# Vision transformer block: patch embedding, tree-path attention, dequantised feed-forward, norms

A Trainium2 kernel in raw Bass, and a series of changes to it. Each change is traced through the code, then its result is given.

The kernel embeds 32 images as 37 tokens of width 256, then walks 11 tiles of three images (111 rows, 74 in the last) through attention, output product, two norms, a feed-forward with dequantised weights and a final norm. Each engine runs its own program of `slot(t)` calls, written out for the first and last slots and looped with `Fori` for slots 4 to 8 (4 to 7 on SP); one slot works on up to six neighbouring tiles at different stages. SP loads and stores, PE multiplies and transposes into PSUM, ScalarE does tanh, exponentials and copies, VectorE the products and normalisations, and Pool the constants, the bias split and the inverse roots. Counting semaphores order every hand-over between engines: a compute producer adds one per tile or step, a DMA adds 16, and the consumer waits for the tile's count. Buffers such as `bank_turn`, `res` and `patches` are reused, so waits must also hold a writer back until the last reader is done.

## The inputs

The reference program's inputs, by name, type and shape:

~~~text
x: float32 [32, 3, 96, 96]
L0_tok_W: float32 [256, 768]
L0_tok_b: float32 [256]
L0_tok_cls_token: float32 [1, 1, 256]
L0_tok_pos_embedding: float32 [1, 37, 256]
L0_attn_Wp: float32 [256, 40]
L0_attn_bp: float32 [40]
L0_attn_Wv: float32 [256, 256]
L0_attn_Wo: float32 [256, 256]
L0_ffn_ln_gamma: float32 [256]
L0_ffn_ln_beta: float32 [256]
L0_ffn_fc1_q: int32 [256, 1024]
L0_ffn_fc1_scales: float32 [2, 1024]
L0_ffn_fc1_bias: float32 [1024]
L0_ffn_fc2_q: int32 [1024, 256]
L0_ffn_fc2_scales: float32 [8, 256]
L0_ffn_fc2_bias: float32 [256]
~~~

## The kernel

This version passes the check below.

~~~python
from contextlib import ExitStack
import concourse.bass as bass
from concourse import mybir
ALU = mybir.AluOpType
ACT = mybir.ActivationFunctionType
F32 = mybir.dt.float32
BF16 = mybir.dt.bfloat16
I32 = mybir.dt.int32
EPS = 1e-5
MASKED = -1e4
ZERO_POINT = 128.0
def vit_block(nc, x, tok_W, tok_b, cls_token, pos, Wp, bp, Wv, Wo, ln_gamma, ln_beta,
              fc1_q, fc1_scales, fc1_bias, fc2_q, fc2_scales, fc2_bias, out):
    B, C, IMG, _ = x.shape
    D, PATCH_DIM = tok_W.shape
    T = pos.shape[1]
    NP = T - 1
    PATCH = 16
    GRID = IMG // PATCH
    KT = PATCH_DIM // 128
    E2 = D // 128
    HALF = B // 2
    HR = HALF * GRID
    HD = Wp.shape[1]
    H = 8
    DEPTH = HD // H
    DH = D // H
    NTOK = B * T
    IT = 3
    R = IT * T
    TILES = -(-B // IT)
    CI = 8
    CHUNKS = B // CI
    CP, CT = CI * NP, CI * T
    F = fc1_q.shape[1]
    FB = F // 128
    FQ = FB // 2
    G1, G2 = fc1_scales.shape[0], fc2_scales.shape[0]
    BR = HD // 4
    UROWS = HD * T
    PARTS = 3
    HALF_AT = 64
    def images(t):
        return min(IT, B - t * IT) if isinstance(t, int) else IT
    def rows(t):
        return images(t) * T
    def there(t):
        return not isinstance(t, int) or 0 <= t < TILES
    def counts(n):
        return not isinstance(n, int) or n > 0
    with ExitStack() as ctx:
        def sb(name, shape, dt=F32):
            return ctx.enter_context(nc.sbuf_tensor(name, shape, dt))
        def ps(name, shape):
            return ctx.enter_context(nc.psum_tensor(name, shape, F32))
        def sem(name):
            return ctx.enter_context(nc.semaphore(name))
        bank_bc = ps("bank_bc", [128, 2, 512])
        bank_cd = ps("bank_cd", [128, 2, 512])
        bank_ctx, bank_turn = bank_cd[:, 0, :], bank_cd[:, 1, :]
        bank_y = ps("bank_y", [128, 512])
        bank_z = ps("bank_z", [128, 512])
        bank_v = ps("bank_v", [128, 512])
        bank_o = ps("bank_o", [128, 512])
        ident = sb("ident", [128, 128])
        x_rows_all = sb("x_rows", [128, 2 * C * PATCH * IMG])
        x_rows = x_rows_all[0:HR, :].rearrange("p (n k) -> p n k", n=2 * C)
        xT = sb("xT", [128, KT, B * NP])
        w_rows = sb("w_rows", [128, E2, PATCH_DIM])
        wT = sb("wT", [128, KT, D])
        pos_rows = sb("pos_rows", [T, D])
        N_VEC = 4 * E2
        vec_rows = sb("vec_rows", [N_VEC, 128])
        vec_cols = sb("vec_cols", [128, N_VEC])
        tokb_col, cls_col, gamma_col, beta_col = (vec_cols[:, i * E2:(i + 1) * E2] for i in range(4))
        posb = sb("posb", [128, E2, T])
        hT = sb("hT", [128, E2, NTOK])
        hT_proj = sb("hT_proj", [128, E2, R])
        hT_res = sb("hT_res", [128, E2, R])
        wvp = sb("wvp", [128, E2, D + HD])
        wp_dh = sb("wp_dh", [128, E2, HD])
        bp_half = sb("bp_half", [HD, 1])
        bp_row = sb("bp_row", [1, HD])
        bp_row_dh = sb("bp_row_dh", [1, HD])
        ones_row = sb("ones_row", [1, 128])
        path_f = sb("path_f", [HD, CT])
        path_rest = sb("path_rest", [HD, CT])
        path_parts = sb("path_parts", [HD, 2, PARTS, CT], BF16)
        q_parts = sb("q_parts", [128, UROWS], BF16)
        pick = sb("pick", [128, NTOK], BF16)
        path_k = sb("path_k", [128, HD])
        agree = sb("agree", [128, HD, T])
        causal = sb("causal", [128, T])
        own_image = sb("own_image", [128, IT])
        horner = sb("horner", [128, 2, H * T])
        sim = sb("sim", [128, H, T])
        probs = sb("probs", [128, H, IT, T])
        v_ones = sb("v_ones", [128, H, DH + 1])
        recip = sb("recip", [128, H])
        ctx_rows = sb("ctx_rows", [128, D])
        ctxT = sb("ctxT", [128, E2, R])
        wo = sb("wo", [128, E2, D])
        stats = sb("stats", [128, 6])
        mv = sb("mv", [128, 2])
        small = sb("small", [128, 4])
        rstd = sb("rstd", [128, 2])
        minus_half = sb("minus_half", [128, 1])
        eps_col = sb("eps_col", [128, 1])
        assert TILES * D <= 2 * PATCH * IMG
        patches = sb("patches", [128, 2 * PATCH * IMG])
        x_pat = patches[0:HR, :].rearrange("p (n g k) -> p n g k", n=2, g=GRID)
        h2 = patches[:, 0:TILES * D].rearrange("p (t d) -> p t d", t=TILES)
        n2 = sb("n2", [128, D])
        hnT = sb("hnT", [128, E2, NTOK])
        q1 = sb("q1", [128, G1, F], I32)
        q2 = sb("q2", [128, G2, D], I32)
        s1 = sb("s1", [128, G1, F])
        s2 = sb("s2", [128, G2, D])
        w1 = sb("w1", [128, G1, F])
        w2 = sb("w2", [128, G2, D])
        BIAS = 32 * PARTS
        bias_f, bias_rest = (w.rearrange("p g n -> p (g n)")[0:BIAS, 0:F + D] for w in (w1, w2))
        bias_mid = sb("bias_mid", [BIAS, F + D], BF16)
        bias_parts = sb("bias_parts", [BIAS, F + D], BF16)
        ones_bf = sb("ones_bf", [BIAS, 128], BF16)
        half_bf = sb("half_bf", [BIAS, 128], BF16)
        th = sb("th", [128, 2, FQ, R])
        act2 = sb("act2", [128, FB, R])
        res = sb("res", [128, D])
        fstats = sb("fstats", [128, 6])
        fmv = sb("fmv", [128, 2])
        fvar = sb("fvar", [128, 1])
        frstd = sb("frstd", [128, 1])
        fin = sb("fin", [128, D])
        path_dram = nc.dram_tensor("path_dram", (2, PARTS, HALF, HD, T), BF16, kind="Internal").ap()
        w_in = sem("w_in")
        x_in = [sem(f"x_in{i}") for i in range(2 * C)]
        par_in = sem("par_in")
        mats_in = sem("mats_in")
        q_in = sem("q_in")
        bias_in = sem("bias_in")
        consts = sem("consts")
        bias_step = sem("bias_step")
        colwise = sem("colwise")
        wT_psum = sem("wT_psum")
        wT_ready = sem("wT_ready")
        pos_psum = sem("pos_psum")
        posb_step = sem("posb_step")
        x_pat_ready = sem("x_pat_ready")
        xT_psum = sem("xT_psum")
        xT_dve = sem("xT_dve")
        xT_act = sem("xT_act")
        tok_psum = sem("tok_psum")
        hT_ready = sem("hT_ready")
        cls_ready = sem("cls_ready")
        path_psum = sem("path_psum")
        path_f_ready = sem("path_f_ready")
        path_hi_ready = sem("path_hi_ready")
        split_step = sem("split_step")
        path_out = sem("path_out")
        q_parts_in = sem("q_parts_in")
        s2_ready = sem("s2_ready")
        dequant = sem("dequant")
        hT_proj_in = sem("hT_proj_in")
        hT_res_in = sem("hT_res_in")
        proj_done = sem("proj_done")
        bcA_done = sem("bcA_done")
        bcB_done = sem("bcB_done")
        path_k_ready = sem("path_k_ready")
        v_ready = sem("v_ready")
        uA_done = sem("uA_done")
        uB_done = sem("uB_done")
        gA_done = sem("gA_done")
        gB_done = sem("gB_done")
        g0_done = sem("g0_done")
        horner_step = sem("horner_step")
        sim_ready = sem("sim_ready")
        probs_ready = sem("probs_ready")
        pv_done = sem("pv_done")
        recip_done = sem("recip_done")
        ctx_ready = sem("ctx_ready")
        ctxT_psum = sem("ctxT_psum")
        ctxT_ready = sem("ctxT_ready")
        wo_done = sem("wo_done")
        mv_ready = sem("mv_ready")
        rstd_step = sem("rstd_step")
        rstd_ready = sem("rstd_ready")
        h2_ready = sem("h2_ready")
        n2_ready = sem("n2_ready")
        n2T_psum = sem("n2T_psum")
        hnT_ready = sem("hnT_ready")
        y_psum = sem("y_psum")
        th_ready = sem("th_ready")
        act_ready = sem("act_ready")
        z_psum = sem("z_psum")
        res_ready = sem("res_ready")
        fmv_ready = sem("fmv_ready")
        frstd_step = sem("frstd_step")
        frstd_ready = sem("frstd_ready")
        fin_ready = sem("fin_ready")
        stored = sem("stored")
        N_CONST = 21
        N_PAR, N_MATS, N_Q = 7, 2, 4
        LOOP = range(4, TILES - 2)
        out_flat = out.rearrange("b t d -> (b t) d")
        def image_rows(ap, n):
            return ap.rearrange("p (b t) -> p b t", t=n)
        def spread(ap, n):
            return ap.rearrange("p (o t) -> p o t", o=1).broadcast_to([ap.shape[0], n, ap.shape[1]])
        block = ctx.enter_context(nc.Block())
        @block.sync
        def _(sp):
            sp.dma_start(w_rows[:], tok_W.rearrange("(e p) k -> p e k", p=128)).then_inc(w_in, 16)
            for half in range(2):
                for c in range(C):
                    n = half * C + c
                    src = x[half * HALF:(half + 1) * HALF, c].rearrange("b (g i) w -> b g (i w)", i=PATCH)
                    sp.dma_start(x_rows[:, n, :], src).then_inc(x_in[n], 16)
            sp.dma_start(wvp[:, :, 0:D], Wv.rearrange("(e p) n -> p e n", p=128)).then_inc(mats_in, 16)
            sp.dma_start(wo[:], Wo.rearrange("(e p) n -> p e n", p=128)).then_inc(mats_in, 16)
            sp.wait_ge(bias_step, 1)
            for part in range(PARTS):
                p = 32 * part
                sp.dma_start(bias_f[p:p + 1, 0:F], fc1_bias.rearrange("(o n) -> o n", o=1)).then_inc(bias_in, 16)
                sp.dma_start(bias_f[p:p + 1, F:F + D], fc2_bias.rearrange("(o n) -> o n", o=1)).then_inc(bias_in, 16)
            def paths_out(c):
                half, first = divmod(c * CI, HALF)
                for part in range(PARTS):
                    if part == 0:
                        sp.wait_ge(path_hi_ready, c + 1)
                    else:
                        sp.wait_ge(split_step, 3 * c + part + 1)
                    sp.dma_start(path_dram[half, part, first:first + CI].rearrange("b r t -> r b t"),
                                 image_rows(path_parts[:, c % 2, part, :], T)).then_inc(path_out, 16)
            def paths_in(half):
                sp.wait_ge(path_out, 16 * PARTS * (half + 1) * CHUNKS // 2)
                sp.dma_start(q_parts[half * HALF_AT:half * HALF_AT + PARTS * HALF, :],
                             path_dram[half].rearrange("n b r t -> (n b) (r t)")).then_inc(q_parts_in, 16)
            def load_proj(t):
                if counts(t):
                    sp.wait_ge(proj_done, t)
                sp.dma_start(hT_proj[:, :, 0:rows(t)],
                             hT[:, :, bass.ds(t * R, rows(t))]).then_inc(hT_proj_in, 16)
            def load_res(t):
                if counts(t):
                    sp.wait_ge(wo_done, t)
                sp.dma_start(hT_res[:, :, 0:rows(t)],
                             hT[:, :, bass.ds(t * R, rows(t))]).then_inc(hT_res_in, 16)
            def store(t):
                n = rows(t)
                sp.wait_ge(fin_ready, t + 1)
                sp.dma_start(out_flat[bass.ds(t * R, n), :], fin[0:n, :]).then_inc(stored, 16)
            def slot(t):
                if there(t + 2):
                    load_proj(t + 2)
                if there(t):
                    load_res(t)
                if there(t - 4):
                    store(t - 4)
            sp.wait_ge(hT_ready, E2)
            sp.wait_ge(cls_ready, E2)
            load_proj(0)
            load_res(0)
            sp.wait_ge(consts, N_CONST)
            paths_out(0)
            paths_out(1)
            paths_in(0)
            load_proj(1)
            sp.dma_start(q1[:], fc1_q.rearrange("(g p) n -> p g n", p=128)).then_inc(q_in, 16)
            sp.dma_start(s1[:], fc1_scales.rearrange("(o g) n -> o g n", o=1).broadcast_to([128, G1, F])).then_inc(q_in, 16)
            sp.dma_start(q2[:], fc2_q.rearrange("(g p) n -> p g n", p=128)).then_inc(q_in, 16)
            sp.dma_start(s2[:], fc2_scales.rearrange("(o g) n -> o g n", o=1).broadcast_to([128, G2, D])).then_inc(q_in, 16)
            paths_out(2)
            sp.wait_ge(hT_ready, E2 * CHUNKS // 2)
            load_proj(2)
            paths_out(3)
            paths_in(1)
            sp.wait_ge(hT_ready, E2 * CHUNKS)
            for t in range(1, LOOP.start):
                slot(t)
            with sp.Fori(LOOP.start, LOOP.stop - 1) as t:
                slot(t)
            for t in range(LOOP.stop - 1, TILES + 4):
                slot(t)
            sp.wait_ge(stored, 16 * TILES)
        @block.gpsimd
        def _(pool):
            def const(ins):
                ins.then_inc(consts, 1)
            const(pool.memset(ident[:], 1.0))
            pool.wait_ge(consts, 1)
            const(pool.affine_select(out=ident[:], in_=ident[:], compare_op=ALU.is_equal, fill=0.0, base=0,
                                     pattern=[[-1, 128]], channel_multiplier=1))
            const(pool.memset(q_parts[:], 0.0))
            const(pool.memset(pick[:], 0.0))
            pool.wait_ge(consts, 4)
            for part in range(PARTS):
                for half in range(2):
                    some = image_rows(pick[half * HALF_AT:(half + 1) * HALF_AT, half * HALF * T:(half + 1) * HALF * T], T)
                    const(pool.affine_select(out=some, in_=some, compare_op=ALU.not_equal, fill=1.0,
                                             base=part * HALF, pattern=[[1, HALF], [0, T]], channel_multiplier=-1))
                pool.wait_ge(consts, 6 + 2 * part)
            const(pool.memset(minus_half[:], -0.5))
            const(pool.memset(eps_col[:], EPS))
            const(pool.memset(ones_row[:], 1.0))
            const(pool.memset(v_ones[:], 1.0))
            const(pool.memset(own_image[:], 0.0))
            pool.wait_ge(consts, 15)
            const(pool.affine_select(out=own_image[:], in_=own_image[:], compare_op=ALU.is_ge, fill=MASKED, base=0,
                                     pattern=[[-T, IT]], channel_multiplier=1))
            pool.wait_ge(consts, 16)
            const(pool.affine_select(out=own_image[:], in_=own_image[:], compare_op=ALU.is_ge, fill=MASKED,
                                     base=T - 1, pattern=[[T, IT]], channel_multiplier=-1))
            const(pool.memset(causal[:], 0.5))
            pool.wait_ge(consts, 18)
            for b in reversed(range(IT)):
                const(pool.affine_select(out=causal[0:T * (b + 1)], in_=causal[0:T * (b + 1)], compare_op=ALU.is_ge,
                                         fill=MASKED, base=T * b, pattern=[[1, T]], channel_multiplier=-1))
                pool.wait_ge(consts, 18 + IT - b)
            def bias_step_done(ins):
                ins.then_inc(bias_step, 1)
            bias_step_done(pool.memset(bias_f, 0.0))
            bias_step_done(pool.memset(ones_bf[:], 1.0))
            bias_step_done(pool.memset(half_bf[:], 0.5))
            def bias_split():
                pool.wait_ge(bias_in, 2 * PARTS * 16)
                bias_step_done(pool.tensor_copy(bias_parts[:], bias_f))
                pool.wait_ge(bias_step, 4)
                bias_step_done(pool.tensor_tensor(bias_rest, bias_f, bias_parts[:], ALU.subtract))
                pool.wait_ge(bias_step, 5)
                bias_step_done(pool.tensor_copy(bias_mid[:], bias_rest))
                pool.wait_ge(bias_step, 6)
                bias_step_done(pool.tensor_copy(bias_parts[32:64], bias_mid[32:64]))
                pool.wait_ge(bias_step, 7)
                bias_step_done(pool.tensor_tensor(bias_parts[64:96], bias_rest[64:96], bias_mid[64:96], ALU.subtract))
                pool.wait_ge(bias_step, 8)
            def last_agreement(t):
                n = rows(t)
                pool.wait_ge(uB_done, t + 1)
                pool.tensor_tensor(agree[0:n, 4 * H:5 * H, :], agree[0:n, 4 * H:5 * H, :],
                                   spread(causal[0:n, :], H), ALU.add).then_inc(g0_done, 1)
            def norms(t):
                n = rows(t)
                pool.wait_ge(mv_ready, t + 1)
                steps = ((small[0:n, 0:1], mv[0:n, 1:2], eps_col[0:n], ALU.add),
                         (rstd[0:n, 0:1], small[0:n, 0:1], minus_half[0:n], ALU.pow),
                         (small[0:n, 1:2], rstd[0:n, 0:1], rstd[0:n, 0:1], ALU.mult),
                         (small[0:n, 2:3], small[0:n, 1:2], mv[0:n, 1:2], ALU.mult),
                         (small[0:n, 3:4], small[0:n, 2:3], eps_col[0:n], ALU.add))
                for i, (dst, a, b, op) in enumerate(steps):
                    pool.tensor_tensor(dst, a, b, op).then_inc(rstd_step, 1)
                    pool.wait_ge(rstd_step, len(steps) * t + i + 1)
                pool.tensor_tensor(rstd[0:n, 1:2], small[0:n, 3:4], minus_half[0:n], ALU.pow).then_inc(rstd_ready, 1)
            def final_norm(t):
                n = rows(t)
                pool.wait_ge(fmv_ready, t + 1)
                pool.tensor_tensor(fvar[0:n], fmv[0:n, 1:2], eps_col[0:n], ALU.add).then_inc(frstd_step, 1)
                pool.wait_ge(frstd_step, t + 1)
                pool.tensor_tensor(frstd[0:n], fvar[0:n], minus_half[0:n], ALU.pow).then_inc(frstd_ready, 1)
            def slot(t):
                if there(t):
                    last_agreement(t)
                if there(t - 2):
                    norms(t - 2)
                if there(t - 4):
                    final_norm(t - 4)
            bias_split()
            for t in range(LOOP.start):
                slot(t)
            with pool.Fori(LOOP.start, LOOP.stop) as t:
                slot(t)
            for t in range(LOOP.stop, TILES + 4):
                slot(t)
        @block.tensor
        def _(pe):
            mm = pe.matmul
            pe.wait_ge(consts, 2)
            pe.wait_ge(w_in, 16)
            for j, bank in enumerate((bank_y, bank_z, bank_v)):
                for k in (2 * j, 2 * j + 1):
                    for e in range(E2):
                        at = (k % 2) * D + e * 128
                        last = pe.transpose(bank[:, at:at + 128], w_rows[:, e, k * 128:(k + 1) * 128], ident[:])
                last.then_inc(wT_psum, 1)
            def turn_block(n):
                pe.wait_ge(x_pat_ready, n + 1)
                for ih, banks in enumerate((bank_bc, bank_cd)):
                    if n > 0:
                        pe.wait_ge(xT_act if ih else xT_dve, n)
                    for g in range(GRID):
                        last = pe.transpose(banks[:, g // 3, (g % 3) * HR:(g % 3 + 1) * HR],
                                            x_pat[:, n % 2, g, ih * 128:(ih + 1) * 128], ident[0:HR, 0:HR])
                    last.then_inc(xT_psum, 1)
            def project(c):
                for e, bank in enumerate((bank_y, bank_z)):
                    if c > 0:
                        pe.wait_ge(hT_ready, E2 * (c - 1) + e + 1)
                    for k in range(KT):
                        last = mm(bank[:, 0:CP], wT[:, k, e * 128:(e + 1) * 128], xT[:, k, c * CP:(c + 1) * CP],
                                  start=(k == 0), stop=(k == KT - 1))
                    last.then_inc(tok_psum, 1)
            def project_paths(c):
                pe.wait_ge(hT_ready, E2 * (c + 1))
                if c > 0:
                    pe.wait_ge(path_f_ready, c)
                for e in range(E2):
                    last = mm(bank_o[0:HD, 0:CT], wvp[:, e, D:D + HD], hT[:, e, c * CT:(c + 1) * CT],
                              start=(e == 0), stop=(e == E2 - 1))
                last.then_inc(path_psum, 1)
            def values_and_paths(t):
                n = rows(t)
                pe.wait_ge(hT_proj_in, 16 * (t + 1))
                if counts(t):
                    pe.wait_ge(v_ready, t)
                    pe.wait_ge(path_k_ready, t)
                mm(bank_v[0:n, 0:D + HD], hT_proj[:, 0, 0:n], wvp[:, 0, :], start=True, stop=False)
                mm(bank_v[0:n, 0:D + HD], hT_proj[:, 1, 0:n], wvp[:, 1, :], start=False, stop=False)
                mm(bank_v[0:n, D:D + HD], ones_row[:, 0:n], bp_row_dh[:], start=False, stop=True).then_inc(proj_done, 1)
            def broadcast_paths(t, second, first_half=False):
                n = rows(t)
                k = PARTS * HALF if first_half else HALF_AT + PARTS * HALF
                if second:
                    pe.wait_ge(uA_done, t + 1)
                elif counts(t):
                    pe.wait_ge(uB_done, t)
                for j in range(2):
                    at = (2 * second + j) * BR * T
                    last = mm(bank_bc[0:n, j, 0:BR * T], pick[0:k, bass.ds(t * R, n)], q_parts[0:k, at:at + BR * T],
                              start=True, stop=True)
                last.then_inc(bcB_done if second else bcA_done, 1)
            def weigh(t):
                n = rows(t)
                pe.wait_ge(probs_ready, t + 1)
                pe.wait_ge(v_ready, t + 1)
                if counts(t):
                    pe.wait_ge(ctx_ready, t)
                for h in range(H):
                    last = mm(bank_ctx[0:n, h * (DH + 1):(h + 1) * (DH + 1)],
                              probs[0:n, h, 0:images(t), :].rearrange("p b q -> p (b q)"), v_ones[0:n, h, :],
                              start=True, stop=True)
                last.then_inc(pv_done, 1)
            def turn_ctx(t):
                n = rows(t)
                pe.wait_ge(ctx_ready, t + 1)
                if counts(t):
                    pe.wait_ge(ctxT_ready, t)
                if counts(t - 1):
                    pe.wait_ge(hnT_ready, t - 1)
                for e in range(E2):
                    last = pe.transpose(bank_turn[:, e * R:e * R + n], ctx_rows[0:n, e * 128:(e + 1) * 128],
                                        ident[0:n, 0:n])
                last.then_inc(ctxT_psum, 1)
            def output_product(t):
                n = rows(t)
                pe.wait_ge(ctxT_ready, t + 1)
                pe.wait_ge(hT_res_in, 16 * (t + 1))
                if counts(t):
                    pe.wait_ge(h2_ready, t)
                else:
                    pe.wait_ge(path_f_ready, CHUNKS)
                mm(bank_o[0:n, 0:D], ctxT[:, 0, 0:n], wo[:, 0, :], start=True, stop=False)
                mm(bank_o[0:n, 0:D], ctxT[:, 1, 0:n], wo[:, 1, :], start=False, stop=False)
                mm(bank_o[0:n, 0:128], hT_res[:, 0, 0:n], ident[:], start=False, stop=False)
                mm(bank_o[0:n, 128:D], hT_res[:, 1, 0:n], ident[:], start=False, stop=True).then_inc(wo_done, 1)
            def turn_normed(t):
                n = rows(t)
                pe.wait_ge(n2_ready, t + 1)
                if counts(t):
                    pe.wait_ge(hnT_ready, t)
                if not there(t + 1):
                    pe.wait_ge(ctxT_ready, t + 1)
                for e in range(E2):
                    last = pe.transpose(bank_turn[:, (E2 + e) * R:(E2 + e) * R + n], n2[0:n, e * 128:(e + 1) * 128],
                                        ident[0:n, 0:n])
                last.then_inc(n2T_psum, 1)
            def hidden(t, q):
                n = rows(t)
                if q == 0:
                    pe.wait_ge(hnT_ready, t + 1)
                if counts(2 * t + q):
                    pe.wait_ge(act_ready, 2 * t + q)
                for i in range(FQ):
                    f = q * FQ + i
                    for e in range(E2):
                        mm(bank_y[:, i * R:i * R + n], w1[:, e, f * 128:(f + 1) * 128],
                           hnT[:, e, bass.ds(t * R, n)], start=(e == 0), stop=False)
                    last = mm(bank_y[:, i * R:i * R + n], bias_parts[:, f * 128:(f + 1) * 128], ones_bf[:, 0:n],
                              start=False, stop=True)
                last.then_inc(y_psum, 1)
            def feed_forward_output(t):
                n = rows(t)
                if counts(t):
                    pe.wait_ge(res_ready, t)
                for f in range(FB):
                    if f % FQ == 0:
                        pe.wait_ge(act_ready, 2 * t + f // FQ + 1)
                    mm(bank_z[0:n, 0:D], act2[:, f, 0:n], w2[:, f, :], start=(f == 0), stop=False)
                mm(bank_z[0:n, 0:D], half_bf[:, 0:n], bias_parts[:, F:F + D], start=False, stop=True).then_inc(z_psum, 1)
            def slot(t, first_half=False):
                if there(t):
                    broadcast_paths(t, 1, first_half)
                if there(t - 3):
                    hidden(t - 3, 0)
                if there(t - 1):
                    weigh(t - 1)
                if there(t - 3):
                    hidden(t - 3, 1)
                if there(t - 1):
                    turn_ctx(t - 1)
                if there(t - 2):
                    turn_normed(t - 2)
                if there(t + 1):
                    values_and_paths(t + 1)
                if there(t - 3):
                    feed_forward_output(t - 3)
                if there(t + 1):
                    broadcast_paths(t + 1, 0, first_half)
                if there(t - 1):
                    output_product(t - 1)
            turn_block(0)
            turn_block(1)
            pe.wait_ge(par_in, 16 * N_PAR)
            for e in range(E2):
                pe.transpose(bank_o[:, e * T:(e + 1) * T], pos_rows[:, e * 128:(e + 1) * 128], ident[0:T, 0:T])
            pe.transpose(bank_o[:, E2 * T:E2 * T + N_VEC], vec_rows[:], ident[0:N_VEC, 0:N_VEC]).then_inc(pos_psum, 1)
            pe.wait_ge(colwise, 1)
            pe.transpose(bank_o[0:HD, E2 * T + N_VEC:E2 * T + N_VEC + 1], bp_row_dh[:], ident[0:1, 0:1]).then_inc(pos_psum, 1)
            turn_block(2)
            pe.wait_ge(wT_ready, 3)
            pe.wait_ge(xT_dve, C)
            pe.wait_ge(xT_act, C)
            project(0)
            project(1)
            pe.wait_ge(cls_ready, E2)
            pe.wait_ge(colwise, 3)
            project_paths(0)
            turn_block(3)
            project_paths(1)
            turn_block(4)
            turn_block(5)
            pe.wait_ge(mats_in, 16 * N_MATS)
            pe.wait_ge(consts, N_CONST)
            pe.wait_ge(xT_dve, 2 * C)
            pe.wait_ge(q_parts_in, 16)
            slot(-1, first_half=True)
            pe.wait_ge(xT_act, 2 * C)
            project(2)
            slot(0, first_half=True)
            project_paths(2)
            project(3)
            project_paths(3)
            slot(1, first_half=True)
            slot(2, first_half=True)
            pe.wait_ge(dequant, 2)
            pe.wait_ge(bias_step, 8)
            slot(3, first_half=True)
            pe.wait_ge(q_parts_in, 32)
            with pe.Fori(LOOP.start, LOOP.stop) as t:
                slot(t)
            for t in range(LOOP.stop, TILES + 3):
                slot(t)
        @block.scalar
        def _(act):
            for dst, src in (
                (pos_rows[:], pos.rearrange("o t d -> (o t) d")),
                (vec_rows[0:E2], tok_b.rearrange("(e p) -> e p", p=128)),
                (vec_rows[E2:2 * E2], cls_token.rearrange("o q (e p) -> (o q e) p", p=128)),
                (vec_rows[2 * E2:3 * E2], ln_gamma.rearrange("(e p) -> e p", p=128)),
                (vec_rows[3 * E2:4 * E2], ln_beta.rearrange("(e p) -> e p", p=128)),
                (bp_row[:], bp.rearrange("(o n) -> o n", o=1)),
                (wp_dh[:], Wp.rearrange("(e p) n -> p e n", p=128)),
            ):
                act.dma_start(dst, src).then_inc(par_in, 16)
            act.preload_act_table(ACT.Exp)
            def x_columns(n):
                act.wait_ge(xT_psum, 2 * n + 2)
                half, c = divmod(n, C)
                dst = xT[:, 2 * c + 1, half * HR * GRID:(half + 1) * HR * GRID].rearrange("p (r a g) -> p a g r", a=2, g=3)
                src = bank_cd[:, :, 0:3 * HR].rearrange("p a (g r) -> p a g r", g=3)
                act.activation(dst, src, ACT.Copy).then_inc(xT_act, 1)
            def paths(c):
                act.wait_ge(path_psum, c + 1)
                if c > 0:
                    act.wait_ge(split_step, 3 * c - 2)
                act.activation(path_f[:], bank_o[0:HD, 0:CT], ACT.Tanh, scale=0.5, bias=bp_half[:]).then_inc(path_f_ready, 1)
                act.wait_ge(path_f_ready, c + 1)
                if c >= 2:
                    act.wait_ge(path_out, 16 * PARTS * (c - 1))
                act.activation(path_parts[:, c % 2, 0, :], path_f[:], ACT.Copy, scale=0.5).then_inc(path_hi_ready, 1)
            def own_paths(t):
                n = rows(t)
                act.wait_ge(proj_done, t + 1)
                if counts(t):
                    act.wait_ge(uB_done, t)
                act.activation(path_k[0:n, :], bank_v[0:n, D:D + HD], ACT.Tanh, scale=0.5).then_inc(path_k_ready, 1)
            def agreements(t):
                n = rows(t)
                act.wait_ge(uA_done, t + 1)
                act.activation(agree[0:n, H:2 * BR, :], agree[0:n, H:2 * BR, :], ACT.Copy, bias=0.5).then_inc(gA_done, 1)
                act.wait_ge(uB_done, t + 1)
                act.activation(agree[0:n, 2 * BR:4 * H, :], agree[0:n, 2 * BR:4 * H, :], ACT.Copy,
                               bias=0.5).then_inc(gB_done, 1)
            def values(t):
                n = rows(t)
                act.wait_ge(proj_done, t + 1)
                if counts(t):
                    act.wait_ge(pv_done, t)
                act.activation(v_ones[0:n, :, 0:DH], bank_v[0:n, 0:D].rearrange("p (h d) -> p h d", h=H),
                               ACT.Copy).then_inc(v_ready, 1)
            def exponentials(t):
                n = rows(t)
                act.wait_ge(sim_ready, t + 1)
                if counts(t):
                    act.wait_ge(pv_done, t)
                for b in range(images(t)):
                    last = act.activation(probs[0:n, :, b, :], sim[0:n], ACT.Exp, scale=1.0 / DEPTH,
                                          bias=own_image[0:n, b:b + 1])
                last.then_inc(probs_ready, 1)
            def ctx_columns(t):
                n = rows(t)
                act.wait_ge(ctxT_psum, t + 1)
                if counts(t):
                    act.wait_ge(n2T_psum, t)
                    act.wait_ge(wo_done, t)
                act.activation(ctxT[:, :, 0:n], bank_turn[:, 0:E2 * R].rearrange("p (e r) -> p e r", e=E2)[:, :, 0:n],
                               ACT.Copy).then_inc(ctxT_ready, 1)
            def normed_columns(t):
                n = rows(t)
                act.wait_ge(n2T_psum, t + 1)
                for e in range(E2):
                    last = act.activation(hnT[:, e, bass.ds(t * R, n)], bank_turn[:, (E2 + e) * R:(E2 + e) * R + n], ACT.Identity,
                                          scale=gamma_col[:, e:e + 1], bias=beta_col[:, e:e + 1])
                last.then_inc(hnT_ready, 1)
            def half_tanh(t, q):
                n = rows(t)
                act.wait_ge(y_psum, 2 * t + q + 1)
                act.activation(th[:, q, :, 0:n], bank_y[:, 0:FQ * R].rearrange("p (f n) -> p f n", f=FQ)[:, :, 0:n],
                               ACT.Tanh, scale=0.5).then_inc(th_ready, 1)
            def slot(t):
                if there(t):
                    agreements(t)
                if there(t - 3):
                    half_tanh(t - 3, 0)
                if there(t):
                    values(t)
                    exponentials(t)
                if there(t - 3):
                    half_tanh(t - 3, 1)
                if there(t - 1):
                    ctx_columns(t - 1)
                if there(t - 2):
                    normed_columns(t - 2)
                if there(t + 1):
                    own_paths(t + 1)
            x_columns(0)
            x_columns(1)
            x_columns(2)
            act.wait_ge(colwise, 3)
            paths(0)
            x_columns(3)
            paths(1)
            x_columns(4)
            x_columns(5)
            act.wait_ge(consts, N_CONST)
            slot(-1)
            slot(0)
            paths(2)
            paths(3)
            slot(1)
            act.wait_ge(q_in, 16 * N_Q)
            act.activation(s2[:], s2[:], ACT.Copy, scale=0.25).then_inc(s2_ready, 1)
            slot(2)
            slot(3)
            with act.Fori(LOOP.start, LOOP.stop) as t:
                slot(t)
            for t in range(LOOP.stop, TILES + 3):
                slot(t)
        @block.vector
        def _(dve):
            tt, ts, stt = dve.tensor_tensor, dve.tensor_scalar, dve.scalar_tensor_tensor
            for j, bank in enumerate((bank_y, bank_z, bank_v)):
                dve.wait_ge(wT_psum, j + 1)
                dve.tensor_copy(wT[:, 2 * j:2 * j + 2, :], bank[:].rearrange("p (k d) -> p k d", k=2)).then_inc(wT_ready, 1)
            def by_patch(n):
                dve.wait_ge(x_in[n], 16)
                if n >= 2:
                    dve.wait_ge(xT_psum, 2 * n - 2)
                dve.tensor_copy(x_pat[:, n % 2].rearrange("p g (i j) -> p g i j", i=PATCH),
                                x_rows[:, n, :].rearrange("p (i g j) -> p g i j", i=PATCH, g=GRID)).then_inc(x_pat_ready, 1)
            def x_columns(n):
                dve.wait_ge(xT_psum, 2 * n + 1)
                half, c = divmod(n, C)
                dst = xT[:, 2 * c, half * HR * GRID:(half + 1) * HR * GRID].rearrange("p (r a g) -> p a g r", a=2, g=3)
                src = bank_bc[:, :, 0:3 * HR].rearrange("p a (g r) -> p a g r", g=3)
                dve.tensor_copy(dst, src).then_inc(xT_dve, 1)
            def tokens(c):
                for e, bank in enumerate((bank_y, bank_z)):
                    dve.wait_ge(tok_psum, E2 * c + e + 1)
                    tt(image_rows(hT[:, e, c * CT:(c + 1) * CT], T)[:, :, 1:T], image_rows(bank[:, 0:CP], NP),
                       spread(posb[:, e, 1:T], CI), ALU.add).then_inc(hT_ready, 1)
            def split_paths(c):
                dve.wait_ge(path_hi_ready, c + 1)
                if c > 0:
                    dve.wait_ge(split_step, 3 * c)
                stt(out=path_rest[:], in0=path_f[:], scalar=0.5, in1=path_parts[:, c % 2, 0, :], op0=ALU.mult,
                    op1=ALU.subtract).then_inc(split_step, 1)
                dve.wait_ge(split_step, 3 * c + 1)
                dve.tensor_copy(path_parts[:, c % 2, 1, :], path_rest[:]).then_inc(split_step, 1)
                dve.wait_ge(split_step, 3 * c + 2)
                tt(path_parts[:, c % 2, 2, :], path_rest[:], path_parts[:, c % 2, 1, :], ALU.subtract).then_inc(split_step, 1)
            def products(t, second):
                n = rows(t)
                if second:
                    dve.wait_ge(bcB_done, t + 1)
                else:
                    dve.wait_ge(bcA_done, t + 1)
                    dve.wait_ge(path_k_ready, t + 1)
                r = slice(second * 2 * BR, (second + 1) * 2 * BR)
                tt(agree[0:n, r, :].rearrange("p (k r) q -> p k r q", k=2),
                   bank_bc[0:n, :, 0:BR * T].rearrange("p k (r q) -> p k r q", q=T),
                   path_k[0:n, r].rearrange("p (k r o) -> p k r o", k=2, o=1).broadcast_to([n, 2, BR, T]),
                   ALU.mult).then_inc(uB_done if second else uA_done, 1)
            def similarities(t):
                n = rows(t)
                def depth(j):
                    return agree[0:n, j * H:(j + 1) * H, :].rearrange("p h q -> p (h q)")
                def part(i):
                    return horner[0:n, i, :]
                dve.wait_ge(gA_done, t + 1)
                stt(out=part(0), in0=depth(0), scalar=1.5, in1=depth(1), op0=ALU.add, op1=ALU.mult).then_inc(horner_step, 1)
                dve.wait_ge(gB_done, t + 1)
                dve.wait_ge(horner_step, 3 * t + 1)
                stt(out=part(1), in0=part(0), scalar=1.0, in1=depth(2), op0=ALU.add, op1=ALU.mult).then_inc(horner_step, 1)
                dve.wait_ge(horner_step, 3 * t + 2)
                stt(out=part(0), in0=part(1), scalar=1.0, in1=depth(3), op0=ALU.add, op1=ALU.mult).then_inc(horner_step, 1)
                dve.wait_ge(g0_done, t + 1)
                dve.wait_ge(horner_step, 3 * t + 3)
                if counts(t):
                    dve.wait_ge(probs_ready, t)
                stt(out=sim[0:n].rearrange("p h q -> p (h q)"), in0=part(0), scalar=1.0, in1=depth(4), op0=ALU.add,
                    op1=ALU.mult).then_inc(sim_ready, 1)
            def normalise_ctx(t):
                n = rows(t)
                weighted = bank_ctx[0:n, 0:H * (DH + 1)].rearrange("p (h d) -> p h d", h=H)
                dve.wait_ge(pv_done, t + 1)
                dve.reciprocal(recip[0:n, :], weighted[:, :, DH]).then_inc(recip_done, 1)
                dve.wait_ge(recip_done, t + 1)
                if counts(t):
                    dve.wait_ge(ctxT_psum, t)
                tt(ctx_rows[0:n, :].rearrange("p (h d) -> p h d", h=H), weighted[:, :, 0:DH],
                   recip[0:n, :].rearrange("p (h o) -> p h o", o=1).broadcast_to([n, H, DH]), ALU.mult).then_inc(ctx_ready, 1)
            def measure(t):
                n = rows(t)
                dve.wait_ge(wo_done, t + 1)
                dve.bn_stats(stats[0:n, :], bank_o[0:n, 0:D])
                dve.drain()
                dve.bn_aggr(mv[0:n, :], stats[0:n, :]).then_inc(mv_ready, 1)
            def normalise(t):
                n = rows(t)
                dve.wait_ge(rstd_ready, t + 1)
                row = h2[0:n, bass.ds(t, 1), :].rearrange("p o d -> p (o d)")
                ts(row, bank_o[0:n, 0:D], mv[0:n, 0:1], rstd[0:n, 0:1], ALU.subtract, ALU.mult).then_inc(h2_ready, 1)
                dve.wait_ge(h2_ready, t + 1)
                if counts(t):
                    dve.wait_ge(n2T_psum, t)
                ts(n2[0:n, :], row, rstd[0:n, 1:2], None, ALU.mult).then_inc(n2_ready, 1)
            def silu(t, q):
                n = rows(t)
                dve.wait_ge(th_ready, 2 * t + q + 1)
                if counts(t):
                    dve.wait_ge(z_psum, t)
                stt(out=act2[:, q * FQ:(q + 1) * FQ, 0:n], in0=th[:, q, :, 0:n], scalar=1.0,
                    in1=bank_y[:, 0:FQ * R].rearrange("p (f n) -> p f n", f=FQ)[:, :, 0:n], op0=ALU.add,
                    op1=ALU.mult).then_inc(act_ready, 1)
            def residual(t):
                n = rows(t)
                dve.wait_ge(z_psum, t + 1)
                if counts(t):
                    dve.wait_ge(fin_ready, t)
                row = h2[0:n, bass.ds(t, 1), :].rearrange("p o d -> p (o d)")
                stt(out=res[0:n, :], in0=row, scalar=2.0, in1=bank_z[0:n, 0:D], op0=ALU.mult,
                    op1=ALU.add).then_inc(res_ready, 1)
                dve.wait_ge(res_ready, t + 1)
                dve.bn_stats(fstats[0:n, :], res[0:n, :])
                dve.drain()
                dve.bn_aggr(fmv[0:n, :], fstats[0:n, :]).then_inc(fmv_ready, 1)
            def final(t):
                n = rows(t)
                dve.wait_ge(frstd_ready, t + 1)
                if counts(t):
                    dve.wait_ge(stored, 16 * t)
                ts(fin[0:n, :], res[0:n, :], fmv[0:n, 0:1], frstd[0:n, 0:1], ALU.subtract, ALU.mult).then_inc(fin_ready, 1)
            def slot(t):
                if there(t):
                    products(t, 1)
                if there(t - 2):
                    measure(t - 2)
                if there(t):
                    similarities(t)
                if there(t - 3):
                    silu(t - 3, 0)
                if there(t - 1):
                    normalise_ctx(t - 1)
                if there(t - 2):
                    normalise(t - 2)
                if there(t - 4):
                    residual(t - 4)
                if there(t - 3):
                    silu(t - 3, 1)
                if there(t - 4):
                    final(t - 4)
                if there(t + 1):
                    products(t + 1, 0)
            by_patch(0)
            by_patch(1)
            x_columns(0)
            by_patch(2)
            x_columns(1)
            dve.wait_ge(par_in, 16 * N_PAR)
            for j in range(DEPTH):
                d = DEPTH - 1 - j
                dve.tensor_copy(bp_row_dh[:, j * H:(j + 1) * H], bp_row[:].rearrange("o (h d) -> o h d", d=DEPTH)[:, :, d])
                last = dve.tensor_copy(wvp[:, :, D + j * H:D + (j + 1) * H],
                                       wp_dh[:].rearrange("p e (h d) -> p e h d", d=DEPTH)[:, :, :, d])
            last.then_inc(colwise, 1)
            dve.wait_ge(pos_psum, 2)
            dve.tensor_copy(vec_cols[:], bank_o[:, E2 * T:E2 * T + N_VEC]).then_inc(colwise, 1)
            ts(bp_half[:], bank_o[0:HD, E2 * T + N_VEC:E2 * T + N_VEC + 1], 0.5, None, ALU.mult).then_inc(colwise, 1)
            dve.wait_ge(colwise, 2)
            for e in range(E2):
                ts(posb[:, e, 1:T], bank_o[:, e * T + 1:(e + 1) * T], tokb_col[:, e:e + 1], None, ALU.add)
                tt(posb[:, e, 0:1], bank_o[:, e * T:e * T + 1], cls_col[:, e:e + 1], ALU.add).then_inc(posb_step, 1)
            x_columns(2)
            dve.wait_ge(posb_step, E2)
            for e in range(E2):
                dve.tensor_copy(image_rows(hT[:, e, :], T)[:, :, 0], posb[:, e, 0:1].broadcast_to([128, B])).then_inc(cls_ready, 1)
            by_patch(3)
            tokens(0)
            by_patch(4)
            tokens(1)
            split_paths(0)
            x_columns(3)
            by_patch(5)
            split_paths(1)
            x_columns(4)
            x_columns(5)
            slot(-1)
            tokens(2)
            slot(0)
            split_paths(2)
            tokens(3)
            split_paths(3)
            slot(1)
            dve.wait_ge(q_in, 16 * N_Q)
            dve.wait_ge(bias_step, 8)
            stt(out=w1[:], in0=q1[:], scalar=-ZERO_POINT, in1=s1[:], op0=ALU.add, op1=ALU.mult).then_inc(dequant, 1)
            slot(2)
            dve.wait_ge(s2_ready, 1)
            stt(out=w2[:], in0=q2[:], scalar=-ZERO_POINT, in1=s2[:], op0=ALU.add, op1=ALU.mult).then_inc(dequant, 1)
            slot(3)
            with dve.Fori(LOOP.start, LOOP.stop) as t:
                slot(t)
            for t in range(LOOP.stop, TILES + 4):
                slot(t)
_INS = ["x", "L0_tok_W", "L0_tok_b", "L0_tok_cls_token", "L0_tok_pos_embedding", "L0_attn_Wp", "L0_attn_bp",
        "L0_attn_Wv", "L0_attn_Wo", "L0_ffn_ln_gamma", "L0_ffn_ln_beta", "L0_ffn_fc1_q", "L0_ffn_fc1_scales",
        "L0_ffn_fc1_bias", "L0_ffn_fc2_q", "L0_ffn_fc2_scales", "L0_ffn_fc2_bias"]
def kernel(**inputs):
    import numpy as np
    import concourse.bacc as bacc
    from concourse.bass_utils import run_bass_kernel_spmd
    nc = bacc.Bacc("TRN2", target_bir_lowering=False, num_devices=1)
    arrays, args = {}, []
    for name in _INS:
        a = np.ascontiguousarray(inputs[name])
        arrays[f"in_{name}"] = a
        args.append(nc.dram_tensor(f"in_{name}", a.shape, mybir.dt.from_np(a.dtype), kind="ExternalInput").ap())
    B = inputs["x"].shape[0]
    _, T, D = inputs["L0_tok_pos_embedding"].shape
    args.append(nc.dram_tensor("out_0", (B, T, D), F32, kind="ExternalOutput").ap())
    vit_block(nc, *args)
    r = run_bass_kernel_spmd(nc, [arrays], core_ids=[0])
    return r.results[0]["out_0"]
~~~

## The check

Each version is built for the chip and then run in the instruction-level simulator with its race detector on. The run must end, and the outputs must be finite and agree with the reference within bounds. A version can fail by a data race (a PSUM bank conflict among them), a semaphore race, a deadlock, NaN or inf, wrong values, a read of memory that it has not written, or a refusal by the build. The simulator fills memory that was never written with NaN and refuses most reads of bytes that still belong to an earlier tile.

## Change 1, to the kernel above

This one passes the check and is taken as given; some later changes start from it.

~~~diff
--- before.py
+++ after.py
@@ -119,7 +119,8 @@
         w1 = sb("w1", [128, G1, F])
         w2 = sb("w2", [128, G2, D])
         BIAS = 32 * PARTS
-        bias_f, bias_rest = (w.rearrange("p g n -> p (g n)")[0:BIAS, 0:F + D] for w in (w1, w2))
+        bias_f = x_rows_all[0:BIAS, 0:F + D]
+        bias_rest = x_rows_all[0:BIAS, F + D:2 * (F + D)]
         bias_mid = sb("bias_mid", [BIAS, F + D], BF16)
         bias_parts = sb("bias_parts", [BIAS, F + D], BF16)
         ones_bf = sb("ones_bf", [BIAS, 128], BF16)
@@ -218,11 +219,6 @@
                     sp.dma_start(x_rows[:, n, :], src).then_inc(x_in[n], 16)
             sp.dma_start(wvp[:, :, 0:D], Wv.rearrange("(e p) n -> p e n", p=128)).then_inc(mats_in, 16)
             sp.dma_start(wo[:], Wo.rearrange("(e p) n -> p e n", p=128)).then_inc(mats_in, 16)
-            sp.wait_ge(bias_step, 1)
-            for part in range(PARTS):
-                p = 32 * part
-                sp.dma_start(bias_f[p:p + 1, 0:F], fc1_bias.rearrange("(o n) -> o n", o=1)).then_inc(bias_in, 16)
-                sp.dma_start(bias_f[p:p + 1, F:F + D], fc2_bias.rearrange("(o n) -> o n", o=1)).then_inc(bias_in, 16)
             def paths_out(c):
                 half, first = divmod(c * CI, HALF)
                 for part in range(PARTS):
@@ -270,6 +266,11 @@
             sp.dma_start(s1[:], fc1_scales.rearrange("(o g) n -> o g n", o=1).broadcast_to([128, G1, F])).then_inc(q_in, 16)
             sp.dma_start(q2[:], fc2_q.rearrange("(g p) n -> p g n", p=128)).then_inc(q_in, 16)
             sp.dma_start(s2[:], fc2_scales.rearrange("(o g) n -> o g n", o=1).broadcast_to([128, G2, D])).then_inc(q_in, 16)
+            sp.wait_ge(bias_step, 1)
+            for part in range(PARTS):
+                p = 32 * part
+                sp.dma_start(bias_f[p:p + 1, 0:F], fc1_bias.rearrange("(o n) -> o n", o=1)).then_inc(bias_in, 16)
+                sp.dma_start(bias_f[p:p + 1, F:F + D], fc2_bias.rearrange("(o n) -> o n", o=1)).then_inc(bias_in, 16)
             paths_out(2)
             sp.wait_ge(hT_ready, E2 * CHUNKS // 2)
             load_proj(2)
@@ -319,6 +320,7 @@
                 pool.wait_ge(consts, 18 + IT - b)
             def bias_step_done(ins):
                 ins.then_inc(bias_step, 1)
+            pool.wait_ge(x_pat_ready, 2 * C)
             bias_step_done(pool.memset(bias_f, 0.0))
             bias_step_done(pool.memset(ones_bf[:], 1.0))
             bias_step_done(pool.memset(half_bf[:], 0.5))
@@ -364,8 +366,9 @@
                     norms(t - 2)
                 if there(t - 4):
                     final_norm(t - 4)
+            slot(0)
             bias_split()
-            for t in range(LOOP.start):
+            for t in range(1, LOOP.start):
                 slot(t)
             with pool.Fori(LOOP.start, LOOP.stop) as t:
                 slot(t)
@@ -442,8 +445,6 @@
             def turn_ctx(t):
                 n = rows(t)
                 pe.wait_ge(ctx_ready, t + 1)
-                if counts(t):
-                    pe.wait_ge(ctxT_ready, t)
                 if counts(t - 1):
                     pe.wait_ge(hnT_ready, t - 1)
                 for e in range(E2):
@@ -465,13 +466,12 @@
             def turn_normed(t):
                 n = rows(t)
                 pe.wait_ge(n2_ready, t + 1)
-                if counts(t):
+                if there(t + 1):
+                    pe.wait_ge(ctxT_ready, t + 2)
+                else:
                     pe.wait_ge(hnT_ready, t)
-                if not there(t + 1):
-                    pe.wait_ge(ctxT_ready, t + 1)
                 for e in range(E2):
-                    last = pe.transpose(bank_turn[:, (E2 + e) * R:(E2 + e) * R + n], n2[0:n, e * 128:(e + 1) * 128],
-                                        ident[0:n, 0:n])
+                    last = pe.transpose(bank_turn[:, e * R:e * R + n], n2[0:n, e * 128:(e + 1) * 128], ident[0:n, 0:n])
                 last.then_inc(n2T_psum, 1)
             def hidden(t, q):
                 n = rows(t)
@@ -507,8 +507,6 @@
                     hidden(t - 3, 1)
                 if there(t - 1):
                     turn_ctx(t - 1)
-                if there(t - 2):
-                    turn_normed(t - 2)
                 if there(t + 1):
                     values_and_paths(t + 1)
                 if there(t - 3):
@@ -517,6 +515,8 @@
                     broadcast_paths(t + 1, 0, first_half)
                 if there(t - 1):
                     output_product(t - 1)
+                if there(t - 2):
+                    turn_normed(t - 2)
             turn_block(0)
             turn_block(1)
             pe.wait_ge(par_in, 16 * N_PAR)
@@ -620,7 +620,6 @@
                 n = rows(t)
                 act.wait_ge(ctxT_psum, t + 1)
                 if counts(t):
-                    act.wait_ge(n2T_psum, t)
                     act.wait_ge(wo_done, t)
                 act.activation(ctxT[:, :, 0:n], bank_turn[:, 0:E2 * R].rearrange("p (e r) -> p e r", e=E2)[:, :, 0:n],
                                ACT.Copy).then_inc(ctxT_ready, 1)
@@ -628,7 +627,7 @@
                 n = rows(t)
                 act.wait_ge(n2T_psum, t + 1)
                 for e in range(E2):
-                    last = act.activation(hnT[:, e, bass.ds(t * R, n)], bank_turn[:, (E2 + e) * R:(E2 + e) * R + n], ACT.Identity,
+                    last = act.activation(hnT[:, e, bass.ds(t * R, n)], bank_turn[:, e * R:e * R + n], ACT.Identity,
                                           scale=gamma_col[:, e:e + 1], bias=beta_col[:, e:e + 1])
                 last.then_inc(hnT_ready, 1)
             def half_tanh(t, q):
@@ -648,10 +647,10 @@
                     half_tanh(t - 3, 1)
                 if there(t - 1):
                     ctx_columns(t - 1)
+                if there(t + 1):
+                    own_paths(t + 1)
                 if there(t - 2):
                     normed_columns(t - 2)
-                if there(t + 1):
-                    own_paths(t + 1)
             x_columns(0)
             x_columns(1)
             x_columns(2)
@@ -795,6 +794,8 @@
                     products(t, 1)
                 if there(t - 2):
                     measure(t - 2)
+                if there(t - 4):
+                    residual(t - 4)
                 if there(t):
                     similarities(t)
                 if there(t - 3):
@@ -803,8 +804,6 @@
                     normalise_ctx(t - 1)
                 if there(t - 2):
                     normalise(t - 2)
-                if there(t - 4):
-                    residual(t - 4)
                 if there(t - 3):
                     silu(t - 3, 1)
                 if there(t - 4):
@@ -852,7 +851,6 @@
             split_paths(3)
             slot(1)
             dve.wait_ge(q_in, 16 * N_Q)
-            dve.wait_ge(bias_step, 8)
             stt(out=w1[:], in0=q1[:], scalar=-ZERO_POINT, in1=s1[:], op0=ALU.add, op1=ALU.mult).then_inc(dequant, 1)
             slot(2)
             dve.wait_ge(s2_ready, 1)
~~~

## Change 2, on top of change 1

~~~diff
--- before.py
+++ after.py
@@ -320,7 +320,6 @@
                 pool.wait_ge(consts, 18 + IT - b)
             def bias_step_done(ins):
                 ins.then_inc(bias_step, 1)
-            pool.wait_ge(x_pat_ready, 2 * C)
             bias_step_done(pool.memset(bias_f, 0.0))
             bias_step_done(pool.memset(ones_bf[:], 1.0))
             bias_step_done(pool.memset(half_bf[:], 0.5))
@@ -366,9 +365,8 @@
                     norms(t - 2)
                 if there(t - 4):
                     final_norm(t - 4)
-            slot(0)
             bias_split()
-            for t in range(1, LOOP.start):
+            for t in range(LOOP.start):
                 slot(t)
             with pool.Fori(LOOP.start, LOOP.stop) as t:
                 slot(t)
~~~

The change removes Pool's `x_pat_ready` wait before the `bias_f` memset and puts `bias_split` ahead of `slot(0)` again. Two things are to be checked: whether the `bias_f` memset in `x_rows_all` is ordered after the image loads and the `by_patch` reads, and whether `bias_in` can reach its full count before Pool runs `last_agreement(0)`.

`bias_f` is `x_rows_all[0:BIAS, 0:F + D]`, 96 partitions by `F + D` columns, and block 0 of `x_rows` is 96 partitions by 1536 columns of the same tensor. `by_patch(0)` reads that block on VectorE and reports in `x_pat_ready`. Before `pool.memset(bias_f, 0.0)` Pool's remaining waits are all on `consts`, which Pool alone raises, ending at 21. No line ties the memset to `x_in[0]` or to the copy. The write to `x_rows` and the read by `by_patch(0)` are a race, and the image load of block 0 is just as unordered. A memset that lands between load and copy turns image pixels into zeros.

The other writes here are ordered. SP issues the six bias loads, 6 x 16 = 96, after `paths_out(1)`, which needs `split_step` 6; `split_paths(1)` follows `by_patch(5)` on VectorE. `load_proj(1)` needs `proj_done` 1 from PE `slot(-1)`. None of this needs `g0_done`, so `bias_split` ahead of `last_agreement(0)` closes no circle. The unordered memset alone breaks the kernel.

Verdict: it fails with a data race.

Result: the version failed with a data race.

~~~text
RaceCondition: Single-core race (core 0)
WRITE(x_rows) without proper synchronization with prior op READ(x_rows) which is DVE instruction #4, but this WRITE is only synchronized with DVE instructions through #0.
Prior Instruction I-1441 : DVE TensorCopy wait:S[x_in0]>=16 out=[dt.float32@patches_set:[[3072, 96], [1, 1536]]] in=[dt.float32@x_rows_set:[[9216, 96], [16, 6], [96, 16], [1, 16]]]  update:S[x_pat_ready]++1
Current Instruction I-239 :  PL Memset wait:S[consts]>=21 out=[dt.float32@x_rows_set:[[9216, 96], [1, 1280]]] mode=Const constant=0  update:S[bias_step]++1
~~~

## Change 3, on top of change 1

~~~diff
--- before.py
+++ after.py
@@ -804,6 +804,8 @@
                     normalise_ctx(t - 1)
                 if there(t - 2):
                     normalise(t - 2)
+                if there(t - 4):
+                    residual(t - 4)
                 if there(t - 3):
                     silu(t - 3, 1)
                 if there(t - 4):
@@ -851,6 +853,7 @@
             split_paths(3)
             slot(1)
             dve.wait_ge(q_in, 16 * N_Q)
+            dve.wait_ge(bias_step, 8)
             stt(out=w1[:], in0=q1[:], scalar=-ZERO_POINT, in1=s1[:], op0=ALU.add, op1=ALU.mult).then_inc(dequant, 1)
             slot(2)
             dve.wait_ge(s2_ready, 1)
~~~

The change adds a `residual(t - 4)` call after `normalise` in the vector engine's `slot`, keeping the earlier call, and restores the `bias_step` wait before `w1` is written. Two things are to be checked: whether `res_ready` and `fmv_ready` advance by the one per tile that their waiters count on, and whether `bias_step` can reach 8 while the vector engine waits there.

`residual(t - 4)` first runs in slot 4, the first `Fori` trip, for tile 0, and now runs twice there. Each call writes `res` with an `stt` that adds one to `res_ready`, then waits with `dve.wait_ge(res_ready, t + 1)`, a count of 1, and reads `res` in `bn_stats`. The first call already brings the count to 1, so the second call's wait passes while its own `stt` is still writing. Its `bn_stats` reads `res` with nothing ordering it after that write. The Trainium skill's "VectorE: DVE Perf Modes" says the drain between two vector instructions does not make such a read safe. The race is on `res`.

The early count also lets `feed_forward_output(1)` overwrite `bank_z`, which the second `stt` reads. That needs the PE to get through `turn_ctx(3)` and `values_and_paths(5)`; the `res` pair is adjacent on one queue and is met first. `fmv_ready` doubles too, after `bn_stats`.

Pool's `last_agreement(1)` follows `bias_split`, and `similarities(1)` waits for its `g0_done` 2. VectorE thus leaves `slot(1)` with `bias_step` at 8, and the restored wait holds nothing.

Verdict: it fails with a data race.

Result: the version failed with a data race.

~~~text
RaceCondition: Single-core race (core 0)
READ(res) without proper synchronization with prior op WRITE(res) which is DVE instruction #112, but this READ is only synchronized with DVE instructions through #110.
Prior Instruction I-1718 : DVE TensorScalarPtr wait:S[fin_ready]>=R[DVE_tmp_1658] out=[dt.float32@res_set:[[256, 111], [1, 256]]] in=[dt.float32@patches_set:R[DVE_tmp_1666][[3072, 111], [1, 256]], 2, dt.float32@bank_z_set:[[512, 111], [1, 256]]] op0=AluOpType.mult reverse0=False op1=AluOpType.add reverse1=False apply_transpose=False is_tensor_scalar_addr=False is_scalar_tensor_tensor=True is_tensor_tensor_scan=False negate_second_output=False  update:S[res_ready]++1
Current Instruction I-1720 : DVE BNStats wait:S[res_ready]>=R[DVE_tmp_1655] out=[dt.float32@fstats_set:[[6, 111], [1, 6]]] in=[dt.float32@res_set:[[256, 111], [1, 256]]] 
~~~

## Change 4, to the kernel above

~~~diff
--- before.py
+++ after.py
@@ -119,7 +119,8 @@
         w1 = sb("w1", [128, G1, F])
         w2 = sb("w2", [128, G2, D])
         BIAS = 32 * PARTS
-        bias_f, bias_rest = (w.rearrange("p g n -> p (g n)")[0:BIAS, 0:F + D] for w in (w1, w2))
+        bias_f = x_rows_all[0:BIAS, 0:F + D]
+        bias_rest = x_rows_all[0:BIAS, F + D:2 * (F + D)]
         bias_mid = sb("bias_mid", [BIAS, F + D], BF16)
         bias_parts = sb("bias_parts", [BIAS, F + D], BF16)
         ones_bf = sb("ones_bf", [BIAS, 128], BF16)
~~~

The change moves `bias_f` and `bias_rest` from `w1` and `w2` to two column ranges of `x_rows_all`, leaving all waits as they were. Two things are to be checked: whether the `bias_f` and `bias_rest` writes are ordered against the image loads and `by_patch` reads of `x_rows`, and whether both ranges fit in `x_rows_all` without overlapping each other.

Block 0 of `x_rows` is columns 0 to 1535 of `x_rows_all` on 96 partitions. SP loads it under `x_in[0]`, and `by_patch(0)` reads it on VectorE, behind three `wT` copies that wait for PE transposes. `bias_f` is now the first `F + D` columns of the same 96 partitions. Pool reaches `pool.memset(bias_f, 0.0)` after waits on `consts` alone, a semaphore that only Pool raises. Neither `x_in` nor `x_pat_ready` is waited for, so the memset's write and the read by `by_patch(0)` are a race on `x_rows`. On a chip the patches copied out can be zeros.

The bias loads wait for `bias_step` 1 and the `bias_rest` write for `bias_in`; neither waits for `by_patch`, so these are further unordered writes. The memset is met first because both stand behind it. `dve.wait_ge(bias_step, 8)` comes after every `by_patch` and protects none of them.

The two ranges are the first `F + D` columns and the next `F + D`, at most 1280 each since `FQ * R` columns must fit a bank of 512, and the tensor has 2 x 3 x 16 x 96 = 9216 columns. They fit and do not overlap, which leaves the missing order as the fault.

Verdict: it fails with a data race.

Result: the version failed with a data race.

~~~text
RaceCondition: Single-core race (core 0)
WRITE(x_rows) without proper synchronization with prior op READ(x_rows) which is DVE instruction #4, but this WRITE is only synchronized with DVE instructions through #0.
Prior Instruction I-1453 : DVE TensorCopy wait:S[x_in0]>=16 out=[dt.float32@patches_set:[[3072, 96], [1, 1536]]] in=[dt.float32@x_rows_set:[[9216, 96], [16, 6], [96, 16], [1, 16]]]  update:S[x_pat_ready]++1
Current Instruction I-239 :  PL Memset wait:S[consts]>=21 out=[dt.float32@x_rows_set:[[9216, 96], [1, 1280]]] mode=Const constant=0  update:S[bias_step]++1
~~~

## Change 5, to the kernel above

~~~diff
--- before.py
+++ after.py
@@ -628,7 +628,7 @@
                 n = rows(t)
                 act.wait_ge(n2T_psum, t + 1)
                 for e in range(E2):
-                    last = act.activation(hnT[:, e, bass.ds(t * R, n)], bank_turn[:, (E2 + e) * R:(E2 + e) * R + n], ACT.Identity,
+                    last = act.activation(hnT[:, e, bass.ds(t * R, n)], bank_turn[:, e * R:e * R + n], ACT.Identity,
                                           scale=gamma_col[:, e:e + 1], bias=beta_col[:, e:e + 1])
                 last.then_inc(hnT_ready, 1)
             def half_tanh(t, q):
~~~

The change makes `normed_columns` read `bank_turn` from column `e * R` instead of `(E2 + e) * R`. Two things are to be checked: whether the columns that `normed_columns` reads hold the transposed `n2` that `turn_normed` wrote for that tile, and whether the `hnT_ready` wait in `turn_ctx` keeps its writes apart from that read.

`turn_normed` still writes `bank_turn[:, (E2 + e) * R:(E2 + e) * R + n]`, which with `E2` = 2 and `R` = 111 starts at columns 222 and 333. The changed read starts at 0 and 111, the columns that `turn_ctx` writes. In PE slot s, `turn_ctx(s - 1)` precedes `turn_normed(s - 2)`, and `normed_columns(s - 2)` waits for the latter's `n2T_psum`. It therefore finds the attention context of tile s - 1 where it needs the normed rows of tile s - 2. In slot 11 the 37 columns past tile 10's 74 rows still hold tile 9's context, and in slot 12 it finds tile 10's. All these columns have been written, so nothing is NaN.

The next write to them is `turn_ctx(s)` in slot s + 1, which waits for `hnT_ready` s - 1. `normed_columns(s - 2)` brings the count to exactly s - 1, so read and overwrite are ordered and no race arises.

`hnT` thus holds gamma times context plus beta. `hidden` multiplies that by `w1`, `feed_forward_output` carries it into `bank_z`, and `residual` adds it to `2.0` times `h2`. The kernel runs to its end with a wrong feed-forward term in every tile.

Verdict: it gives wrong values.

Result: the version gave wrong values.

~~~text
output 0 (32, 37, 256): relative error 4.212e-01 (under 2e-2 is asked for); farthest at (16, 7, 51): 2.7153217792510986 for -3.020937204360962
~~~

## Change 6, to the kernel above

~~~diff
--- before.py
+++ after.py
@@ -319,6 +319,7 @@
                 pool.wait_ge(consts, 18 + IT - b)
             def bias_step_done(ins):
                 ins.then_inc(bias_step, 1)
+            pool.wait_ge(x_pat_ready, 2 * C)
             bias_step_done(pool.memset(bias_f, 0.0))
             bias_step_done(pool.memset(ones_bf[:], 1.0))
             bias_step_done(pool.memset(half_bf[:], 0.5))
@@ -364,8 +365,9 @@
                     norms(t - 2)
                 if there(t - 4):
                     final_norm(t - 4)
+            slot(0)
             bias_split()
-            for t in range(LOOP.start):
+            for t in range(1, LOOP.start):
                 slot(t)
             with pool.Fori(LOOP.start, LOOP.stop) as t:
                 slot(t)
~~~

The change makes Pool wait for `x_pat_ready` to reach `2 * C` before the `bias_f` memset, and run `slot(0)` before `bias_split`. Two things are to be checked: whether all `by_patch` calls can complete while the sync queue waits on `bias_step`, and whether `last_agreement(0)` can complete without anything that waits for `bias_step` to reach 8.

SP stops at `sp.wait_ge(bias_step, 1)` after issuing `w_in`, all six `x_in` loads and `mats_in`; the parameter loads are on ScalarE's queue. The last copy, `by_patch(5)`, stands behind `tokens(1)`, `split_paths(0)` and `x_columns(3)`. These need `project(1)`, `paths(0)` and `turn_block(3)`, whose waits are on `hT_ready`, `cls_ready`, `colwise`, `path_psum`, `path_f_ready`, `x_pat_ready` up to 4 and the `xT` counts, all raised by VectorE, ScalarE and PE. So `x_pat_ready` reaches 2 x 3 = 6 with SP stopped. The memset then raises `bias_step`, and SP goes on.

`last_agreement(0)` waits for `uB_done` 1, from `products(0, 1)` in VectorE's `slot(0)`. That needs `bcB_done` 1 from PE's `slot(0)`, which needs `q_parts_in` 16 from `paths_in(0)`. Outside Pool, the two waits for `bias_step` 8 stand later: on VectorE after `slot(1)`, on PE before `slot(3)`. Pool finishes `slot(0)`, and `bias_split` gets its 6 x 16 = 96 in `bias_in`, since SP issues those loads before `paths_out(0)`. `w1` and `w2`, where the bias is staged, are still written after count 8.

Verdict: it passes the check.

Result: the version passed the check.
